# A change to a kernel

A Trainium2 kernel in raw Bass. Each change is traced through the code before it is run; then its result is given, and at the end why.

## The inputs

From the reference program:

~~~python
kernel_name = 'mk_decoder_preln_d1_seqx_r4_e86fe8'
~~~

The reference program's inputs, by name, type and shape:

~~~text
x: float32 [16, 256, 512]
fside_S2_0: float32 [256]
ctx_2048: float32 [16, 256, 512]
L0_attn_w_qkv: float32 [1536, 512]
L0_attn_w_proj: float32 [512, 512]
L0_xattn_k: float32 [32, 512]
L0_ffn_gate_w: float32 [512, 1536]
L0_ffn_up_w: float32 [512, 1536]
L0_ffn_down_w: float32 [1536, 512]
L0_ffn_gate_scale: float32 [1536]
L0_ffn_up_scale: float32 [1536]
L0_ffn_down_scale: float32 [512]
~~~

## The kernel

This version passes the check below. Parts that the changes do not touch are left out, as marked.

~~~python
from contextlib import ExitStack
import concourse.bass as bass
from concourse import mybir
# ... lines 4 to 9 stand in the diff
AXIS = mybir.AxisListType
P = 128
RMAX = bass.bass_isa.ReduceOp.max
EPS = 1e-5
ROUND = 1.5 * 2.0 ** 23
MASKED = -1e30
FP8_STEP = 1.5 * 2.0 ** 20
# ... lines 17 to 21 left out
    def wait_ge(self, sem, value):
        if value > self.seen.get(sem, 0):
            self.eng.wait_ge(sem, value)
            self.seen[sem] = value
# ... lines 26 to 44 left out
def decoder_kernel(nc, x, skip, ctx_in, w_qkv, w_proj, k_turned, w_gate, w_up, w_down,
                   gate_scale, up_scale, down_scale, x1_dram, wq8_dram, out):
    V, S, G, T, Y = nc.vector, nc.scalar, nc.gpsimd, nc.tensor, nc.sync
    B, N, C = x.shape
    HEADS, D = 16, C // 16
    CB = C // P
    NT = N // P
    M_HEADS, M_POS = k_turned.shape[0], N // k_turned.shape[0]
# ... lines 53 to 65 left out
    NX, NPACK, NP = 8, 3, 3
    HIGH_ON_ACT = (1, 2, 3, 4, 5, 6, 7)
    with ExitStack() as ctx:
# ... lines 69 to 72 left out
        def signal(name):
            return ctx.enter_context(nc.semaphore(name))
        def signals(name, n):
            return [signal(f"{name}{i}") for i in range(n)]
# ... lines 77 to 84 left out
        skips = sb(ctx, "skips", [P, M_HEADS, M_POS], F32)
        GROUP = 4
# ... lines 87 to 99 left out
        x_sb = [q(f"x_sb{i}", [P, NT, C], F32) for i in range(NX)]
# ... lines 101 to 136 left out
        GROUPS = M_HEADS // GROUP
        MT = B * M_POS
        L = C
        LB = L // P
        HALF = MT * M_POS // 2
        HB = B // 2
# ... lines 143 to 148 left out
        wg = q("wg", [P, CB, INNER], F16)
        wu = q("wu", [P, CB, INNER], F16)
        wd = q("wd", [P, IB, C], F16)
        down_bc = q("down_bc", [P, C], F32)
        c_sb = q("c_sb", [P, L], F32)
        hankel = q("hankel", [P, L], F32)
        toep = [q(f"toep{i}", [P, L], F32) for i in range(2)]
# ... lines 156 to 161 stand in the diff
        c_skip = q("c_skip", [P, LB, MT], F32)
        kv_all = [q(f"kv{i}", [P, LB, B, M_POS, M_POS], F32) for i in range(2)]
        kv = [kv_all[i // LB][:, i % LB] for i in range(2 * LB)]
        kv_sum = q("kv_sum", [P, B, M_POS, M_POS], F32)
# ... lines 166 to 172 stand in the diff
        fnl = q("fnl", [P, GROUP, C], F16)
        fT = q("fT", [P, CB, 2, GN], F16)
        sil = [q(f"sil{i}", [P, GN], F32) for i in range(2)]
        fu = [q(f"fu{i}", [P, GN], F32) for i in range(2)]
        fuH = q("fuH", [P, IB, GN], F16)
        fuL = [q(f"fuL{i}", [P, GN], F16) for i in range(IB - 4)]
        with ExitStack() as down_prep:
            d_raw = [sb(down_prep, f"d_raw{i}", [P, C], F32) for i in range(2)]
            d_pow = [sb(down_prep, f"d_pow{i}", [P, C], F32) for i in range(2)]
        fuL += [q(f"fuL{i}", [P, GN], F16) for i in range(IB - 4, IB)]
        yo = [q(f"yo{i}", [P, C], F32) for i in range(2)]
        x1_head = x1_dram.rearrange("(b h i) c -> h b i c", h=M_HEADS, i=M_POS)
        out_head = out.rearrange("b (h i) c -> h b i c", h=M_HEADS)
        ctx_head = ctx_in.rearrange("b (h i) c -> h b i c", h=M_HEADS)
# ... lines 187 to 193 stand in the diff
        xmax_done, c_done, inv_done = signal("xmax"), signal("c"), signal("inv")
        xround_done, diag_done = signal("xround"), signal("diag")
        cbc_pe, cbc_done, xqT_pe, xqT_done = signal("cbc_pe"), signal("cbc"), signal("xqT_pe"), signal("xqT")
        wsum_done, wtot_pe, wscale_done = signal("wsum"), signal("wtot_pe"), signal("wscale")
        score_scale_done = signal("score_scale")
        wround_done, tern_done, wtr_pe = signal("wround"), signal("tern"), signal("wtr_pe")
        wT_act, wT_dve = signal("wT_act"), signal("wT_dve")
        tab_pe, tab_done = signal("tab_pe"), signal("tab")
        qk_pe, qk_scaled, qk_high, qk_low = signal("qk_pe"), signal("qk_scaled"), signal("qk_high"), signal("qk_low")
        packed = signals("packed", NPACK)
# ... lines 204 to 210 left out
        o_sum, o_round, c2_done = signal("o_sum"), signal("o_round"), signal("c2")
        oqT_pe, oqT_done = signal("oqT_pe"), signal("oqT")
        proj_pe, x1_done = signal("proj_pe"), signal("x1")
        fw_in, fw_stored = signals("fw_in", 2), signal("fw_stored")
        fw_mask, fw_pow_done, fw_scaled, fw_added, fw_taken = (signal("fw_mask"), signal("fw_pow"), signal("fw_scaled"),
                                                               signal("fw_added"), signal("fw_taken"))
        m_xin, m_cin, m_tin = signals("m_xin", GROUP), signal("m_cin"), signal("m_tin")
# ... lines 218 to 223 stand in the diff
        m_own, m_sh, m_shc = signal("m_own"), signal("m_sh"), signal("m_shc")
        m_y, m_zm, m_z, m_o, m_x2 = signal("m_y"), signal("m_zm"), signal("m_z"), signal("m_o"), signal("m_x2")
        gate_up_in, down_in = signal("gate_up_in"), signal("down_in")
        d_in = signals("d_in", 2)
        d_pow_done, d_added, d_taken = signal("d_pow"), signal("d_added"), signal("d_taken")
        mx_done, mall_done, bound_done = signal("mx"), signal("mall"), signal("bound")
        f_var, f_rstd, f_shift, f_n, f_nh, f_nl = (signal("f_var"), signal("f_rstd"), signal("f_shift"),
# ... lines 231 to 234 left out
        f_stored = signals("f_stored", 2)
# ... lines 236 to 293 left out
        def x1_stored_but_two(w):
            for b in range(B - NX, B - 2):
                w.wait_ge(x1_out[b % NX], 16 * (b // NX + 1))
        def x1_stored(w, t):
            x1_stored_but_two(w)
            w.wait_ge(x1_last[t], 32)
# ... lines 300 to 307 left out
        HEAD_STEPS = 2 * LB
# ... lines 309 to 312 left out
        MIX_STEPS = M_HEADS * HEAD_STEPS
# ... lines 314 to 318 left out
        def row_bank(n):
            if n < 2 * LB * GROUP:
                return (y_bank + gu_tiles + [shared_bank])[n % 6]
            return y_bank[n % 2]
        def n_shared(h, s):
            return SHARED_STEPS * (h - SHARED_FROM) + s + 1
        def row_of(h, s):
            return SHARED_ROWS[s // 2]
        SCALE_DOWN_AT = 20
        def groups(g, begin, steps):
            for gi in range(GROUPS):
# ... lines 330 to 337 stand in the diff
        def down_block(g, at):
            ib, k = divmod(g - DOWN_AT - at, DOWN_PACE)
            return ib if k == 0 and 0 <= ib < IB else None
        def on_gpsimd(h):
            return 1 <= h < GROUP
        def kv_counts(heads):
            more = sum(2 for h in range(heads) if on_gpsimd(h))
# ... lines 345 to 350 left out
        def tensor_program(tensor):
# ... lines 352 to 473 left out
            def turn_c(h, banks):
                bank = banks.take(("cT", h), w, (m_cT, h + 1))
                w.wait_ge(m_cin, 16 * (h + 1))
                for lb in range(LB):
                    made = T.transpose(bank[:, lb * P:(lb + 1) * P], c_sb[:, lb * P:(lb + 1) * P], ident[:])
                made.then_inc(m_ctr, 1)
# ... lines 480 to 496 left out
            for t in STEPS:
# ... lines 498 to 503 left out
                for b, k in batches(t, FINISH, 14):
# ... lines 505 to 509 left out
                    elif b == B - 2:
# ... lines 511 to 514 left out
                    elif k == 0:
# ... lines 516 to 520 left out
                for b, k in project_steps(t):
                    if k < 4:
                        multiply_qk(b, k)
                    elif k in V_AT:
# ... lines 525 to 534 left out
                if t == PREFETCHED_AT:
                    turn_c(0, misc1)
            misc2.freed[:] = misc1.freed[:2]
            w.wait_ge(*misc1.freed[2])
            w.wait_ge(max_done, B * PAIRS)
            def turn_v(h):
                bank = misc2.take(("vT", h), w, (m_vT, h + 1))
                w.wait_ge(m_v, h + 1)
                for lb in range(LB):
# ... lines 544 to 550 stand in the diff
            def tap(h, d):
                return toep[h % 2][:, d * P:(d + 1) * P]
            def keys_values(h, kb, half):
                w.wait_ge(*kv_made(h, kb))
                return kv[LB * (h % 2) + kb][:, half * HB:(half + 1) * HB, :, :].rearrange("p b j i -> p (b j i)")
            def mix_shared(h, s):
                part, half = divmod(s, 2)
                w.wait_ge(m_kvs, 3 * (h - SHARED_FROM) + part + 1)
                w.wait_ge(m_zm, 2 * LB * GROUP)
                w.wait_ge(m_shc, n_shared(h, s) - 1)
                T.matmul(shared_bank[:], tap(h, (2, 0, 1)[part]),
                         (kv_sum, kv12, kv_sum)[part][:, half * HB:(half + 1) * HB, :, :].rearrange("p b j i -> p (b j i)"),
                         start=True, stop=True).then_inc(m_sh, 1)
            def mix(h, s):
                lb, half, n = row_of(h, s), s % 2, 2 * LB * h + s
                to = row_bank(n)[:]
                w.wait_ge(m_toep, h + 1)
                if h >= GROUP:
                    w.wait_ge(m_zm, n - 1)
                elif n >= 6:
                    w.wait_ge(m_zm, n - 5)
# ... lines 572 to 574 left out
                elif lb == 0:
                    made = T.matmul(to, tap(h, 0), keys_values(h, 0, half), start=True, stop=True)
                elif lb == 2:
                    w.wait_ge(m_own, 2 * (h - SHARED_FROM) + 1)
                    made = T.matmul(to, toep_own[:, 0, :], keys_values(h, 1, half), start=True, stop=True)
                elif lb == 1:
# ... lines 581 to 586 left out
            def turn_back(h):
                bank = misc2.take(("o", h), w, (m_x2, h + 1))
                w.wait_ge(m_oc, h + 1)
                for lb in range(LB):
                    made = T.transpose(bank[:, lb * P:(lb + 1) * P], oT[h % 2][:, lb, :], ident[:])
# ... lines 592 to 628 left out
            gu.freed[:] = [(m_zm, 2 * LB * GROUP)] * 3
# ... lines 630 to 632 left out
            for g in range(ALL_STEPS):
                h, s = divmod(g, HEAD_STEPS)
                if g < MIX_STEPS:
# ... lines 636 to 638 left out
                if g == MIX_STEPS or (1 <= h < M_HEADS and s == back_at(h)):
# ... lines 640 to 647 left out
                    else:
                        t, second = DOWN_ORDER[u - 2 * IB]
                        down(gi, t, second == 1)
                if h < M_HEADS - 1:
                    prepare(h + 1, s)
        def vector_program(vector):
            w = Waits(vector)
# ... lines 655 to 661 stand in the diff
                for t in range(NT):
                    chain.wait()
                    chain.step(V.bn_stats(stats[:, t, :], xs[:, t, :]))
                    chain.wait()
                    made = V.bn_aggr(sm[:, 2 * t:2 * t + 2], stats[:, t, :])
                    if t < NT - 1:
                        chain.step(made)
                made.then_inc(stats_done, 1)
            def max_in(b):
# ... lines 671 to 673 left out
                V.tensor_reduce(out=sm[:, 8:10], in_=xn[:], op=ALU.max, axis=AXIS.X, apply_absolute_value=True).then_inc(xmax_done, 1)
# ... lines 675 to 678 left out
            def magnitude(i):
                w.wait_ge(wraw_in[i], 16)
                V.tensor_reduce(out=wsums[:, i:i + 1], in_=wraw[i][:], op=ALU.add, axis=AXIS.XY,
                                apply_absolute_value=True).then_inc(wsum_done, 1)
            def weight_scale(n, at, use):
                w.wait_ge(wtot_pe, use + 1)
                bank = misc1.of["wtot", use]
                chain.step(V.tensor_reduce(out=ws[:, at:at + 1], in_=bank[:, 0:n], op=ALU.add, axis=AXIS.X))
                chain.wait()
                chain.step(V.tensor_scalar(ws[:, at:at + 1], ws[:, at:at + 1], 1.0 / (n * C * C), EPS, ALU.mult, ALU.max))
# ... lines 689 to 702 left out
            def scale_qk(b, g2):
# ... lines 704 to 709 left out
                V.tensor_tensor(qkt[n % 3][:], bank[:].rearrange("p (g n) -> p g n", g=2),
                                cbc[b % 2][:].unsqueeze(1).broadcast_to([P, 2, N]), ALU.mult).then_inc(qk_scaled, 1)
            def split_v(b, t):
# ... lines 713 to 718 left out
                V.tensor_scalar(vHL[b % 3][:, t, :, 0:D], bank[:].rearrange("p (h d) -> p h d", h=HEADS),
                                small[b % 4][:, 12 + t:13 + t], None, ALU.mult).then_inc(v_high, 1)
                w.wait_ge(v_high, n + 1)
                V.scalar_tensor_tensor(out=vHL[b % 3][:, t, :, VW:VW + D], in0=bank[:].rearrange("p (h d) -> p h d", h=HEADS),
                                       scalar=small[b % 4][:, 12 + t:13 + t], in1=vHL[b % 3][:, t, :, 0:D],
                                       op0=ALU.mult, op1=ALU.subtract).then_inc(v_low, 1)
            def take_max(n):
                b, p = divmod(n, PAIRS)
                w.wait_ge(s_pe, n + 1)
                V.tensor_reduce(out=blockmax[b % 2][:, p, :], in_=s_qk[:, 0:6, :], op=ALU.max, axis=AXIS.X,
                                negate=True).then_inc(max_done, 1)
            def join_max(use):
# ... lines 731 to 736 left out
                V.tensor_reduce(out=nm[:, 1, 0:H_HEADS], in_=bm[:, :, 0:4].rearrange("p a (h m) -> p a h m", m=2),
                                op=ALU.min, axis=AXIS.X)
                V.tensor_reduce(out=nm[:, 0, 0:H_HEADS], in_=bm[:, :, 4:6].unsqueeze(3),
                                op=ALU.min, axis=AXIS.X).then_inc(negmax_done, 1)
# ... lines 741 to 749 left out
            def finish(b, k):
# ... lines 751 to 753 left out
                if k == 0:
# ... lines 755 to 757 left out
                    chain.step(V.tensor_tensor(raw[:, 0, :, 0:D], raw[:, 0, :, 0:D], raw[:, 0, :, VW:VW + D], ALU.add))
                elif k == 1:
# ... lines 760 to 763 left out
                    V.tensor_tensor(o_sb[:, :, 0:C].rearrange("p t (h d) -> p t h d", d=D), oraw[b % 2][:, :, :, 0:D], rl.unsqueeze(3).broadcast_to([P, NT, HEADS, D]),
                                    ALU.mult).then_inc(o_mult, 1)
                elif k == 2:
# ... lines 767 to 769 left out
                    V.tensor_reduce(out=am, in_=o_sb[:], op=ALU.max, axis=AXIS.X, apply_absolute_value=True).then_inc(omax_done, 1)
                elif k == 3:
# ... lines 772 to 777 left out
            def add_out(b, t):
                xs, c2 = x_sb[b % NX], osmalls[b % 2][:, NT * 3:NT * 4]
                w.wait_ge(proj_pe, out_count(b, t))
                V.scalar_tensor_tensor(out=xs[:, t, :], in0=misc1.of["proj", b, t][:], scalar=c2[:, t:t + 1],
                                       in1=xs[:, t, :], op0=ALU.mult, op1=ALU.add).then_inc(x1_done, 1)
            def finish_last():
# ... lines 784 to 789 left out
                chain.step(V.tensor_tensor(raw[:, 0, :, 0:D], raw[:, 0, :, 0:D], raw[:, 0, :, VW:VW + D], ALU.add))
# ... lines 791 to 793 left out
                for t in range(NT):
                    if t == 1:
                        w.wait_ge(o_sum, B)
                    V.tensor_tensor(o_sb[:, t, 0:C].rearrange("p (h d) -> p h d", d=D), raw[:, t, :, 0:D],
                                    rl[:, t, :].unsqueeze(2).broadcast_to([P, HEADS, D]), ALU.mult).then_inc(o_mult, 1)
                    w.wait_ge(o_mult, b + t + 1)
                    V.tensor_reduce(out=am[:, t:t + 1], in_=o_sb[:, t, :], op=ALU.max, axis=AXIS.X,
# ... lines 801 to 823 left out
            def weight_bound():
                chain.step(V.tensor_reduce(out=mx[:, 0:2], in_=wmax[:], op=ALU.max, axis=AXIS.X))
                w.wait_ge(tab_done, 1)
                chain.wait()
                V.tensor_reduce(out=mx[:, 2:4], in_=cols[:, 0:2 * IB].rearrange("p (m b) -> p m b", m=2), op=ALU.max,
                                axis=AXIS.X, apply_absolute_value=True).then_inc(mx_done, 1)
# ... lines 830 to 837 left out
            chain.step(V.tensor_tensor(ws[:, 4:5], ws[:, 0:1], ws[:, 0:1], ALU.mult))
            chain.wait()
            V.tensor_scalar(ws[:, 4:5], ws[:, 4:5], SCORE_SCALE, None, ALU.mult).then_inc(score_scale_done, 1)
# ... lines 841 to 851 left out
            chain.step(V.tensor_tensor(ws[:, 5:6], ws[:, 0:1], ws[:, 2:3], ALU.mult))
# ... lines 853 to 855 left out
            chain.step(V.tensor_scalar(o_sb[:, :, C], ones[:, 0:NT], ws[:, 1:2], EPS, ALU.mult, ALU.mult))
            w.wait_ge(tab_pe, 1)
            V.tensor_copy(cols[:], misc1.of["tab"][:, 0:2 * IB]).then_inc(tab_done, 1)
            for t in STEPS:
# ... lines 860 to 866 left out
                for b, k in batches(t, FINISH, 14):
                    if b < B - 1:
                        finish(b, k)
                    elif k == 0:
# ... lines 871 to 876 left out
                for b, k in batches(t, NORM_AT, LOAD_AHEAD + 11, 2):
                    if k == LOAD_AHEAD:
                        stats_in(b)
                    elif k == LOAD_AHEAD + 4:
                        max_in(b)
                    elif k == LOAD_AHEAD + 5:
# ... lines 883 to 893 left out
            def prepare(h, k):
                xs, sm = x_grp[h // GROUP % 3][:, h % GROUP, :], mstat[h % 2]
                mean, var, rstd, shift = (sm[:, 6 + j:7 + j] for j in range(4))
                if k == 0:
# ... lines 898 to 906 left out
                    V.tensor_scalar(rstd, var, EPS, None, ALU.add).then_inc(m_var, 1)
                elif k == 1:
                    w.wait_ge(m_rstd, h + 1)
                    V.scalar_tensor_tensor(out=shift, in0=mean, scalar=-1.0, in1=rstd, op0=ALU.mult,
                                           op1=ALU.mult).then_inc(m_shift, 1)
                if k in (4, 5) and not on_gpsimd(h):
                    lb = k - 4
                    w.wait_ge(m_cT, h + 1)
                    w.wait_ge(m_vT, h + 1)
                    if h >= 2:
                        w.wait_ge(m_y, 2 * LB * (h - 1))
                    V.tensor_tensor(
                        kv[LB * (h % 2) + lb][:],
                        vT[:, lb, :].rearrange("p (b i) -> p b i", b=B).unsqueeze(2).broadcast_to([P, B, M_POS, M_POS]),
                        cT[h % 2][:, lb, :].rearrange("p (b j) -> p b j", b=B).unsqueeze(3).broadcast_to([P, B, M_POS, M_POS]),
                        ALU.mult).then_inc(m_kv, 1)
            def sum_skip(h):
                w.wait_ge(m_kvk, h + 1)
# ... lines 925 to 934 stand in the diff
                own = slice(half * HB * M_POS, (half + 1) * HB * M_POS)
                w.wait_ge(m_y, n + 1)
                w.wait_ge(m_cT, h + 1)
                bank = row_bank(n)
                y = bank[:].rearrange("p (b j i) -> p b j i", b=HB, i=M_POS)
                weight = cT[h % 2][:, lb, own].rearrange("p (b i) -> p b i", b=HB).unsqueeze(2).broadcast_to([P, HB, M_POS, M_POS])
                if h >= SHARED_FROM and lb > 0:
                    for step, part in enumerate({1: (1, 2), 2: (0, 1), 3: (0, 2)}[lb]):
                        w.wait_ge(m_shc, n_shared(h, 2 * part + half))
# ... lines 944 to 955 stand in the diff
                V.tensor_tensor(xs, misc2.of["o", h][:], xs, ALU.add).then_inc(m_x2, 1)
            def fuse(gi, ib):
                n = IB * gi + ib
                w.wait_ge(f_silu, n + 1)
                w.wait_ge(f_gu, 2 * n + 2)
                w.wait_ge(bound_done, 1)
                if n >= 2:
                    w.wait_ge(f_fl, n - 1)
                V.scalar_tensor_tensor(out=fu[n % 2][:], in0=gu.of["gu", gi, ib, 1][:], scalar=us[:, ib:ib + 1],
                                       in1=sil[n % 2][:], op0=ALU.mult, op1=ALU.mult).then_inc(f_fuse, 1)
            def norm(gi, k):
# ... lines 967 to 969 left out
                if k in (0, 1):
# ... lines 971 to 978 left out
                    if k == 1:
                        chain.wait()
                        V.tensor_scalar(rstd, mv[:, 1::2], EPS, None, ALU.add).then_inc(f_var, 1)
                elif k == 2:
                    w.wait_ge(f_rstd, gi + 1)
                    V.scalar_tensor_tensor(out=shift, in0=mv[:, 0::2], scalar=-1.0, in1=rstd, op0=ALU.mult,
                                           op1=ALU.mult).then_inc(f_shift, 1)
            def unit(gi, u):
                if 2 <= u <= 2 * IB and u % 2 == 0:
                    fuse(gi, u // 2 - 1)
                if u - 1 in DOWN_END:
# ... lines 990 to 995 left out
                    V.tensor_tensor(yo[n % 2][:], gu.of["down", gi, t][:], down_bc[:], ALU.mult).then_inc(f_y, 1)
            def down_weights(ib):
# ... lines 998 to 1003 left out
                V.tensor_scalar(pw[:], pw[:], FP8_MIN_NORMAL, FP8_STEP, ALU.max, ALU.mult).then_inc(d_pow_done, 1)
            def fuse_bound():
                w.wait_ge(mall_done, 1)
                chain.step(V.tensor_tensor(bound[:], mall[:, 0:2], mall[:, 2:4], ALU.mult))
                chain.wait()
                chain.step(V.scalar_tensor_tensor(out=bound[:, 0:1], in0=bound[:, 0:1], scalar=4.0 * C * C, in1=bound[:, 1:2],
                                                  op0=ALU.mult, op1=ALU.mult))
# ... lines 1011 to 1015 left out
                chain.step(V.tensor_scalar(bound[:, 0:1], bound[:, 0:1], 2.0 ** -14, None, ALU.mult))
# ... lines 1017 to 1019 left out
                chain.step(V.tensor_scalar(us, us, bound[:, 1:2], None, ALU.mult))
            def scale_down():
                w.wait_ge(down_in, 16)
                chain.wait()
                V.tensor_scalar(down_bc[:], down_bc[:], bound[:, 0:1], None, ALU.mult).then_inc(bound_done, 1)
            for k in range(PREPARE_STEPS):
                prepare(0, k)
                if k == 0:
                    w.wait_ge(c2_done, B + 1)
                    add_out(B - 1, 1)
                if k == 1:
                    fuse_bound()
            part1_done(w)
            for g in range(ALL_STEPS):
# ... lines 1034 to 1041 stand in the diff
                    add_mixed(h - 1)
                for gi, u in groups(g, UNIT_AT, UNIT_STEPS):
                    unit(gi, u)
                for gi, k in groups(g, GROUP_NORM_AT, NORM_STEPS):
                    norm(gi, k)
                if h < M_HEADS - 1:
                    prepare(h + 1, s)
# ... lines 1049 to 1052 left out
        def scalar_program(scalar):
            w = Waits(scalar)
            def moments(b):
                sm = small[b % 4]
                w.wait_ge(stats_done, b + 1)
                S.activation(sm[:, 4:6], sm[:, 1:2 * NT:2], ACT.Copy, bias=EPS)
                S.activation(sm[:, 14:16], sm[:, 0:2 * NT:2], ACT.Copy, scale=-1.0).then_inc(var_done, 1)
            def step_in(b):
                sm = small[b % 4]
                w.wait_ge(xmax_done, b + 1)
                S.activation(sm[:, 12:14], sm[:, 8:10], ACT.Copy, scale=1.0 / 127.0).then_inc(c_done, 1)
            def normalise(b):
                xs, sm = x_sb[b % NX], small[b % 4]
# ... lines 1066 to 1068 left out
                for t in range(NT):
                    made = S.activation(xn[:, t, 0:C], xs[:, t, :], ACT.Identity, bias=sm[:, 6 + t:7 + t], scale=sm[:, 4 + t:5 + t])
                made.then_inc(xn_done, 1)
            def round_in(b, t):
# ... lines 1073 to 1076 left out
                S.activation(xn[:, t, 0:C], xn[:, t, 0:C], ACT.Copy, bias=ROUND, scale=sm[:, 10 + t:11 + t]).then_inc(xround_done, 1)
            def diagonal(b):
# ... lines 1079 to 1083 left out
                for t in range(NT):
                    made = S.activation(diag[:, t, :], ident[:], ACT.Copy, scale=sm[:, 12 + t:13 + t])
                made.then_inc(diag_done, 1)
            def copy_c(b):
# ... lines 1088 to 1090 left out
                S.activation(cbc[b % 2][:], misc1.of["cbc", b][:, 0:N], ACT.Copy).then_inc(cbc_done, 1)
            def copy_xqT(b, j):
# ... lines 1093 to 1096 left out
                S.activation(xqT[b % 3][:, 2 * j:2 * j + 2, :], src, ACT.Copy, bias=-ROUND).then_inc(xqT_done, 1)
            def round_weights(i):
# ... lines 1099 to 1101 left out
                S.activation(wraw[i][:], wraw[i][:], ACT.Copy, bias=ROUND, scale=ws[:, 2 * use + 1:2 * use + 2]).then_inc(wround_done, 1)
            def copy_weights(i):
                dst, o_first = (wqkvT, i * C) if i < 3 else (wprojT, 0)
                for ob in range(0, WB, 2):
                    w.wait_ge(wtr_pe, WB * i + ob + 1)
                    src = misc1.of["wT", i, ob][:].bitcast(BF16)[:, 0:CB * P].rearrange("p (c o) -> p c o", c=CB)
                    S.activation(dst[:, :, o_first + ob * P:o_first + (ob + 1) * P], src, ACT.Copy).then_inc(wT_act, 1)
            def high_qk(b, g2):
# ... lines 1110 to 1113 left out
                S.activation(qkhl[b % 2][:, qk, 0, g0:g0 + 2, :], qkt[n % 3][:], ACT.Copy).then_inc(qk_high, 1)
            def high_max(use):
# ... lines 1116 to 1119 left out
                S.activation(nmT[use % 2][0:32, :], misc1.of["mT", use][0:32, 0:N], ACT.Copy).then_inc(mT_high, 1)
            def exponentials(n):
# ... lines 1122 to 1125 left out
                S.activation(pT[n % NP][:], s_kq[:, 0:6, :], ACT.Exp, scale=ws[:, 4:5]).then_inc(exp_done, 1)
            def high_part(n):
# ... lines 1128 to 1130 left out
                S.activation(pH[n % NP][:], pT[n % NP][:], ACT.Copy).then_inc(high_act, 1)
            def weighed(n):
# ... lines 1133 to 1137 left out
                S.activation(oraw[b % 2][:, :, 2 * p:2 * p + 2, :], acc, ACT.Copy).then_inc(pv_out, 1)
            def finish(b, k):
                osmall = osmalls[b % 2]
                am, step, inv, c2 = (osmall[:, NT * j:NT * (j + 1)] for j in range(4))
                if k == 3:
# ... lines 1143 to 1145 left out
                    S.activation(step, am, ACT.Copy, scale=1.0 / 127.0).then_inc(ostep_done, 1)
                for t in range(NT):
                    if k == OUT_ROUND_AT[t]:
                        w.wait_ge(oscale_done, b + 1)
                        S.activation(o_sb[:, t, 0:C], o_sb[:, t, 0:C], ACT.Copy, bias=ROUND, scale=inv[:, t:t + 1]).then_inc(o_round, 1)
                if k == OUT_ROUND_AT[1]:
# ... lines 1152 to 1154 left out
                    S.activation(c2, step, ACT.Copy, scale=ws[:, 5:6]).then_inc(c2_done, 1)
# ... lines 1156 to 1158 left out
            def copy_oqT(b, t):
# ... lines 1160 to 1163 left out
                S.activation(oqT[:, :, t * P:(t + 1) * P], src, ACT.Copy, bias=-ROUND).then_inc(oqT_done, 1)
            def finish_last():
# ... lines 1166 to 1170 left out
                for t in range(NT):
                    w.wait_ge(omax_done, b + t + 1)
                    S.activation(step[:, t:t + 1], am[:, t:t + 1], ACT.Copy, scale=1.0 / 127.0).then_inc(ostep_done, 1)
                    w.wait_ge(oscale_done, b + t + 1)
                    S.activation(o_sb[:, t, 0:C], o_sb[:, t, 0:C], ACT.Copy, bias=ROUND, scale=inv[:, t:t + 1]).then_inc(o_round, 1)
# ... lines 1176 to 1180 left out
                    S.activation(c2[:, t:t + 1], step[:, t:t + 1], ACT.Copy, scale=ws[:, 5:6]).then_inc(c2_done, 1)
                copy_oqT(b, 1)
            def scale_piece(n):
                w.wait_ge(fw_pow_done, n + 1)
                S.activation(fw_pow[n % 2][:], fw_pow[n % 2][:], ACT.Copy, scale=FP8_STEP).then_inc(fw_scaled, 1)
            def turn_taps(h):
                w.wait_ge(m_tin, 16 * (h + 1))
                if h >= 2:
                    w.wait_ge(m_y, 2 * LB * (h - 1))
                S.activation(toep[h % 2][:], hankel[:, ::-1], ACT.Copy).then_inc(m_toep, 1)
            def copy_cT(h, banks):
                w.wait_ge(m_ctr, h + 1)
                if h >= 2:
                    w.wait_ge(m_z, 2 * LB * (h - 1))
                    w.wait_ge(m_ck, h - 1)
                S.activation(cT[h % 2][:].rearrange("p a b -> p (a b)"), banks.of["cT", h][:], ACT.Copy).then_inc(m_cT, 1)
            S.dma_start(rows_s[0:IB, :], gate_scale.rearrange("(b p) -> b p", p=P)).then_inc(rows_in, 16)
            S.dma_start(rows_s[IB:2 * IB, :], up_scale.rearrange("(b p) -> b p", p=P)).then_inc(rows_in, 16)
            S.dma_start(skips[:].rearrange("p h i -> p (h i)"), skip.rearrange("(o n) -> o n", o=1).broadcast_to([P, N])).then_inc(skips_in, 16)
# ... lines 1200 to 1227 left out
            for t in STEPS:
# ... lines 1229 to 1234 left out
                for b, k in batches(t, FINISH, 14):
                    if b < B - 1:
                        finish(b, k)
                    elif k == 0:
# ... lines 1239 to 1267 left out
                    copy_cT(0, misc1)
            scored(w)
            def prepare(h, k):
                if k == 0 and h > 0:
                    turn_taps(h)
                elif k == 2:
                    xs, sm = x_grp[h // GROUP % 3][:, h % GROUP, :], mstat[h % 2]
# ... lines 1275 to 1281 stand in the diff
                    if h > 0:
# ... lines 1283 to 1288 stand in the diff
                    w.wait_ge(m_zm, 2 * LB * (h - 1) + (4 if s // 2 == 1 else 6) + s % 2 + 1)
                S.activation(shared[s][:], shared_bank[:], ACT.Copy).then_inc(m_shc, 1)
            def silu(gi, ib):
                n = IB * gi + ib
                w.wait_ge(f_gu, 2 * n + 1)
                w.wait_ge(tab_done, 1)
                if n >= 2:
                    w.wait_ge(f_fuse, n - 1)
                S.activation(sil[n % 2][:], gu.of["gu", gi, ib, 0][:], ACT.Silu, scale=gs[:, ib:ib + 1]).then_inc(f_silu, 1)
            def high_fu(gi, ib):
# ... lines 1299 to 1302 left out
                S.activation(fuH[:, ib, :], fu[n % 2][:], ACT.Copy).then_inc(f_fh, 1)
            def norm(gi, k):
                sm = fstat[gi % 2]
                rstd, shift = sm[:, 6 + 2 * GROUP:6 + 3 * GROUP], sm[:, 6 + 3 * GROUP:6 + 4 * GROUP]
                if k in (2, 3):
                    for t in (2 * (k - 2), 2 * (k - 2) + 1):
# ... lines 1309 to 1312 left out
                        S.activation(fn[n % 2][:], x_grp[gi % 3][:, t, :], ACT.Identity, bias=shift[:, t:t + 1],
# ... lines 1314 to 1317 left out
                        S.activation(fnh[:, t, :], fn[n % 2][:], ACT.Copy).then_inc(f_nh, 1)
                elif k in (5, 6) and gi == GROUPS - 1:
                    for cb in (2 * (k - 5), 2 * (k - 5) + 1):
# ... lines 1321 to 1324 left out
                        S.activation(fT[:, cb, :, :], src, ACT.Copy).then_inc(f_T, 1)
# ... lines 1326 to 1336 left out
            for g in range(ALL_STEPS):
                h, s = divmod(g, HEAD_STEPS)
                if SHARED_FROM <= h < M_HEADS and s < SHARED_STEPS:
                    copy_shared(h, s)
                for gi, u in groups(g, UNIT_AT, UNITS):
                    unit(gi, u)
                for gi, k in groups(g, GROUP_NORM_AT, NORM_STEPS):
# ... lines 1344 to 1349 stand in the diff
            G.memset(ident[:], 0.0).then_inc(const_done, 1)
            w.wait_ge(const_done, 1)
            G.affine_select(out=ident[:], in_=ident[:], compare_op=ALU.not_equal, fill=1.0, base=0,
                            pattern=[[-1, P]], channel_multiplier=1).then_inc(const_done, 1)
            G.memset(ones[:], 1.0).then_inc(const_done, 1)
            G.memset(minus_half[:], -0.5).then_inc(const_done, 1)
            G.memset(xn[:, :, C], EPS).then_inc(const_done, 1)
# ... lines 1357 to 1374 left out
            def power_in(b):
# ... lines 1376 to 1380 left out
                G.tensor_tensor(sm[:, 6:8], sm[:, 14:16], sm[:, 4:6], ALU.mult).then_inc(shift_done, 1)
# ... lines 1382 to 1394 left out
            def sum_parts(b):
                raw = oraw[b % 2]
                w.wait_ge(pv_out, PAIRS * (b + 1))
                G.tensor_tensor(raw[:, 1, :, 0:D], raw[:, 1, :, 0:D], raw[:, 1, :, VW:VW + D], ALU.add).then_inc(o_sum, 1)
            def add_piece(n):
                w.wait_ge(fw_scaled, n + 1)
                G.tensor_tensor(fw_raw[n % 2][:], fw_raw[n % 2][:], fw_pow[n % 2][:], ALU.add).then_inc(fw_added, 1)
# ... lines 1402 to 1435 left out
            def prepare(h, k):
# ... lines 1437 to 1442 left out
                if k == 6 and h >= SHARED_FROM:
# ... lines 1444 to 1446 left out
                    G.tensor_tensor(kv_sum[:], block(h, 0), block(h, 1), ALU.add).then_inc(m_kvs, 1)
                if k == 7:
                    make_kv(h, 2)
            def block(h, lb):
                return kv[LB * (h % 2) + lb][:]
            def make_kv(h, lb):
                w.wait_ge(m_cT, h + 1)
                w.wait_ge(m_vT, h + 1)
                if h >= 2:
                    w.wait_ge(m_y, 2 * LB * (h - 1))
                G.tensor_tensor(
                    block(h, lb),
                    vT[:, lb, :].rearrange("p (b i) -> p b i", b=B).unsqueeze(2).broadcast_to([P, B, M_POS, M_POS]),
                    cT[h % 2][:, lb, :].rearrange("p (b j) -> p b j", b=B).unsqueeze(3).broadcast_to([P, B, M_POS, M_POS]),
                    ALU.mult).then_inc(m_kvp, 1)
            def make_own(h):
                taps = toep[h % 2][:].rearrange("p (d c) -> p d c", d=LB)
                w.wait_ge(m_toep, h + 1)
                w.wait_ge(m_y, 2 * LB * h)
                chain.step(G.tensor_tensor(toep_own[:, 0:2, :], taps[:, 0:2, :], taps[:, 2:3, :].broadcast_to([P, 2, P]), ALU.add))
                chain.wait()
                G.tensor_tensor(toep_own[:, 0:2, :], taps[:, 1::2, :], toep_own[:, 0:2, :], ALU.subtract).then_inc(m_own, 1)
            def within(h, s):
                if s == 0 and h >= SHARED_FROM:
# ... lines 1471 to 1475 left out
                    G.tensor_tensor(kv12[:], block(h, 1), block(h, 2), ALU.add).then_inc(m_kvs, 1)
                if s == 1:
                    make_kv(h, 3)
                if s == 2 and h >= SHARED_FROM:
                    w.wait_ge(m_sh, n_shared(h, 1))
                    G.tensor_tensor(kv_sum[:], block(h, 0), block(h, 2), ALU.add).then_inc(m_kvs, 1)
                if s == 3:
                    if h >= SHARED_FROM:
                        taps = toep[h % 2][:].rearrange("p (d c) -> p d c", d=LB)
                        G.tensor_tensor(toep_own[:, 2, :], taps[:, 0, :], taps[:, 1, :], ALU.add).then_inc(m_own, 1)
                    diagonal = kv_all[h % 2][:].rearrange("p l b j i -> p (l b) (j i)")[:, :, ::M_POS + 1]
# ... lines 1487 to 1490 left out
                        w.wait_ge(m_g, h)
                    G.tensor_tensor(kv_skip[:], diagonal, skips[:, h:h + 1, :].broadcast_to([P, LB * B, M_POS]),
                                    ALU.mult).then_inc(m_kvk, 1)
            def spread_skip(h):
                w.wait_ge(m_g, h + 1)
                if h > 0:
# ... lines 1497 to 1502 stand in the diff
                if ib >= IB - 4:
                    w.wait_ge(d_taken, IB)
                G.tensor_tensor(fuL[ib][:], fu[n % 2][:], fuH[:, ib, :], ALU.subtract).then_inc(f_fl, 1)
            def norm(gi, k):
                if k == 1:
                    rstd = fstat[gi % 2][:, 6 + 2 * GROUP:6 + 3 * GROUP]
                    w.wait_ge(f_var, gi + 1)
                    G.tensor_tensor(rstd, rstd, minus_half[:, 0:GROUP], ALU.pow).then_inc(f_rstd, 1)
                elif k in (3, 4):
# ... lines 1512 to 1517 left out
            def unit(gi, u):
# ... lines 1519 to 1522 left out
                if u - 2 in DOWN_END:
# ... lines 1524 to 1526 left out
                    G.tensor_tensor(yo[n % 2][:], yo[n % 2][:], x_grp[gi % 3][:, t, :], ALU.add).then_inc(f_out, 1)
            def down_weights(ib):
                raw, pw = d_raw[ib % 2], d_pow[ib % 2]
                w.wait_ge(d_pow_done, ib + 1)
                G.tensor_tensor(raw[:], raw[:], pw[:], ALU.add).then_inc(d_added, 1)
                w.wait_ge(d_added, ib + 1)
                G.tensor_tensor(wd[:, ib, :], raw[:], pw[:], ALU.subtract).then_inc(d_taken, 1)
            for k in range(PREPARE_STEPS):
                prepare(0, k)
            part1_done(w)
            for g in range(ALL_STEPS):
# ... lines 1538 to 1543 stand in the diff
                    unit(gi, u)
                for gi, k in groups(g, GROUP_NORM_AT, NORM_STEPS):
                    norm(gi, k)
                if h < M_HEADS - 1:
                    prepare(h + 1, s)
                if (ib := down_block(g, 1)) is not None:
                    down_weights(ib)
        def sync_program(sync):
            w = Waits(sync)
# ... lines 1553 to 1559 stand in the diff
                w.wait_ge(qk_high, 4 * (b + 1))
                w.wait_ge(qk_low, 4 * (b + 1))
                if b >= NPACK:
                    w.wait_ge(st_pe, PAIRS * (b - NPACK + 1))
                for r in range(R):
                    for j in range(4):
                        q_part, k_part = j // 2, j % 2
                        Y.dma_start(pack[j * D:(j + 1) * D, :, r, :, :],
                                    hl[r * D:(r + 1) * D, q_part:3 + k_part:2 + k_part - q_part, :, :]).then_inc(packed[b % NPACK], 16)
            def store_half(b, t):
                w.wait_ge(x1_done, out_count(b, t))
                Y.dma_start(x1_dram[b * N + t * P:b * N + (t + 1) * P, :], x_sb[b % NX][:, t, :]).then_inc(x1_last[t], 16)
            def store_x1(b):
                w.wait_ge(x1_done, 2 * (b + 1))
                Y.dma_start(x1_dram[b * N:(b + 1) * N, :].rearrange("(t p) c -> p t c", p=P),
                            x_sb[b % NX][:]).then_inc(x1_out[b % NX], 16)
            def load_piece(n):
# ... lines 1577 to 1579 left out
                cb, o = divmod(at, INNER // PIECE)
                wT_ready(w, 3)
                if n >= 2:
                    w.wait_ge(fw_taken, n - 1)
                Y.dma_start(fw_raw[n % 2][:], (w_gate, w_up)[m][cb * P:(cb + 1) * P, o * PIECE:(o + 1) * PIECE]).then_inc(fw_in[n % 2], 16)
            def store_piece(n):
                m, at = divmod(n, PIECES // 2)
# ... lines 1587 to 1593 stand in the diff
                turned = bass.AP(tensor=k_turned.tensor, offset=h * k_turned.shape[1], ap=[[1, P], [1, L]])
                Y.dma_start(hankel[:], turned).then_inc(m_tin, 16)
            load_x(0)
            qkv_view = w_qkv.rearrange("(g t p) c -> g p t c", p=P, t=WB)
            for i in range(3):
                Y.dma_start(wraw[i][:], qkv_view[i]).then_inc(wraw_in[i], 16)
            load_x(1)
            Y.dma_start(wraw[3][:], w_proj.rearrange("(g t p) c -> g p t c", p=P, t=WB)[0]).then_inc(wraw_in[3], 16)
# ... lines 1602 to 1626 left out
            def load_first(h):
                x1_stored_but_two(w)
                Y.dma_start(x_grp[0][0:(B - 2) * M_POS, h, :], x1_head[h, 0:B - 2]).then_inc(m_xin[h], 16)
            def load_rows(b, h):
                w.wait_ge(x1_done, out_count(b, 0))
                Y.dma_start(x_grp[0][b * M_POS:(b + 1) * M_POS, h, :],
                            x_sb[b % NX][h * M_POS:(h + 1) * M_POS, 0, :]).then_inc(m_xrows[h], 16)
            def load_x1(h):
                gi = h // GROUP
                x1_stored(w, h * M_POS // P)
                if h % GROUP == 0 and gi >= 3:
                    w.wait_ge(f_out, GROUP * (gi - 2))
                Y.dma_start(x_grp[gi % 3][:, h % GROUP, :], x1_head[h]).then_inc(m_xin[h % GROUP], 16)
# ... lines 1640 to 1643 left out
            def gate_up_load(k):
                m, cb = divmod(k, CB)
                n = INNER // PIECE
                Y.dma_start((wg, wu)[m][:, cb, :].rearrange("p (n c) -> p n c", c=PIECE),
                            wq8[m, cb * n:(cb + 1) * n].rearrange("n p c -> p n c")).then_inc(gate_up_in, 16)
            def down_load(ib):
                if ib >= 2:
                    w.wait_ge(d_taken, ib - 1)
                Y.dma_start(d_raw[ib % 2][:], w_down[ib * P:(ib + 1) * P, :]).then_inc(d_in[ib % 2], 16)
            def turn_fn(gi, t):
                w.wait_ge(f_nl, GROUP * gi + t + 1)
                if gi > 0:
# ... lines 1656 to 1661 stand in the diff
                Y.dma_start(out_head[n], yo[n % 2][:]).then_inc(f_stored[n % 2], 16)
            for h in range(2):
                load_first(h)
            for b in (B - 2, B - 1):
                for h in range(2):
                    load_rows(b, h)
            for t in range(NT):
                for b in (B - 2, B - 1):
                    store_half(b, t)
            load_taps(1)
            load_ctx(1)
            part1_done(w)
            Y.dma_start(down_bc[:], down_scale.rearrange("(o c) -> o c", o=1).broadcast_to([P, C])).then_inc(down_in, 16)
            for g in range(ALL_STEPS):
# ... lines 1676 to 1681 stand in the diff
                    down_load(0)
                    down_load(1)
                if (ib := down_block(g, 1)) is not None and ib + 2 < IB:
                    down_load(ib + 2)
                for gi, k in groups(g, GROUP_NORM_AT, NORM_STEPS):
                    if k in (3, 4) and gi < GROUPS - 1:
                        turn_fn(gi, 2 * (k - 3))
# ... lines 1689 to 1692 left out
            for i in range(2):
                w.wait_ge(f_stored[i], 16 * (M_HEADS // 2))
# ... lines 1695 to 1722 left out
~~~

## The check

Each version is built for the chip and then run in the instruction-level simulator with its race detector on. The run must end, and the outputs must be finite and agree with the reference within bounds. A version can fail by a data race, a semaphore race, a deadlock, NaN or inf, wrong values, a read of memory that it has not written, or a refusal by the build. The simulator fills memory that was never written with NaN and refuses most reads of bytes that still belong to an earlier tile. The race detector takes semaphore waits and drains, with what follows from them, as order. Queue order serves between TensorE's matmuls and transposes, except in the row-tile case below; on another engine it does not order a compute instruction's write after an earlier compute instruction's read, whatever the distance. It also counts as data races, when nothing orders them, two engines on one PSUM bank and 32-partition quadrant, reads included; two matmuls from different row tiles of one tiling mode into one bank and quadrant; and two Pool instructions in which different Q7 cores both read or both write the same 16 partitions, the cores being counted from each operand's start partition. A wait on an engine's compute instruction covers its earlier compute instructions. Most reads of SBUF or PSUM bytes last written under another tensor's name are refused, padding included.

## Change 1, to the kernel above

~~~diff
--- before.py
+++ after.py
@@ -4,6 +4,7 @@
 F32 = mybir.dt.float32
 F16 = mybir.dt.float16
 BF16 = mybir.dt.bfloat16
+I16 = mybir.dt.int16
 I32 = mybir.dt.int32
 ALU = mybir.AluOpType
 ACT = mybir.ActivationFunctionType
@@ -156,6 +157,7 @@
         cT = [q(f"cT{i}", [P, LB, MT], F32) for i in range(2)]
         x_grp = [q(f"x_grp{i}", [P, GROUP, C], F32) for i in range(3)]
         v_sb = q("v_sb", [P, L], F32)
+        planes = q("planes", [P, 2, L], I16)
         vT = q("vT", [P, LB, MT], F32)
         kv_skip = q("kv_skip", [P, LB * B, M_POS], F32)
         g_skip = q("g_skip", [P, LB * B], F32)
@@ -166,7 +168,7 @@
         kv12 = q("kv12", [P, B, M_POS, M_POS], F32)
         shared = [q(f"shared{i}", [P, HALF], F32) for i in range(6)]
         toep_own = q("toep_own", [P, 3, P], F32)
-        z = [q(f"z{i}", [P, HB, M_POS, M_POS], F32) for i in range(2)]
+        z = q("z", [P, HB, M_POS, M_POS], F32)
         oT = [q(f"oT{i}", [P, LB, MT], F32) for i in range(2)]
         fn = [q(f"fn{i}", [P, C], F32) for i in range(2)]
         fnh = q("fnh", [P, GROUP, C], F16)
@@ -187,7 +189,7 @@
         const_done = signal("const_done")
         C_IDENT, C_BASE, C_PART1, C_ONCE = 2, 7, 16, 21
         rows_in = signal("rows_in")
-        x_in, x1_out, x1_last = signals("x_in", NX), signals("x1_out", NX), signals("x1_last", NT)
+        x_in, x1_out, x1_last = signals("x_in", 4), signals("x1_out", NX), signals("x1_last", NT)
         wraw_in = signals("wraw_in", 4)
         vec_step, act_step, pool_step = signal("vec_step"), signal("act_step"), signal("pool_step")
         stats_done, var_done, shift_done, xn_done = signal("stats"), signal("var"), signal("shift"), signal("xn")
@@ -218,6 +220,7 @@
         m_xrows = signals("m_xrows", 2)
         m_toep, m_var, m_rstd, m_shift, m_v = (signal("m_toep"), signal("m_var"), signal("m_rstd"),
                                                signal("m_shift"), signal("m_v"))
+        m_csplit, m_cturned = signal("m_csplit"), signal("m_cturned")
         m_ctr, m_cT, m_vtr, m_vT = signal("m_ctr"), signal("m_cT"), signal("m_vtr"), signal("m_vT")
         m_kvk, m_g, m_ck, m_oc, skips_in = signal("m_kvk"), signal("m_g"), signal("m_ck"), signal("m_oc"), signal("skips_in")
         m_kv, m_kvp, m_kvs = signal("m_kv"), signal("m_kvp"), signal("m_kvs")
@@ -330,8 +333,11 @@
                 k = g - begin - gi * GROUP_STEPS
                 if 0 <= k < steps:
                     yield gi, k
+        C_TURNED_FROM = 2
+        def words(tile):
+            return tile.bitcast(I16).rearrange("p (n s) -> p n s", s=2)
         def back_at(h):
-            return 4 if h < GROUP else 2
+            return 4 if h < GROUP else 3
         DOWN_AT, DOWN_PACE = 3, 3
         def turned(n):
             return 16 * 2 * GROUP * n
@@ -544,7 +550,7 @@
                     made = T.transpose(bank[:, lb * P:(lb + 1) * P], v_sb[:, lb * P:(lb + 1) * P], ident[:])
                 made.then_inc(m_vtr, 1)
             def prepare(h, k):
-                if k == 2 and h > 0:
+                if k == 2 and 0 < h < C_TURNED_FROM:
                     turn_c(h, misc2)
                 if k == 3:
                     turn_v(h)
@@ -655,7 +661,7 @@
             chain = Chain(w, vec_step)
             def stats_in(b):
                 xs, sm = x_sb[b % NX], small[b % 4]
-                w.wait_ge(x_in[b % NX], 16 * (b // NX + 1))
+                w.wait_ge(x_in[b % 4], 16 * (b // 4 + 1))
                 if b >= 4:
                     w.wait_ge(v_low, 2 * (b - 3))
                     w.wait_ge(diag_done, b - 3)
@@ -925,10 +931,6 @@
                 if h > 0:
                     w.wait_ge(m_ck, h)
                 V.tensor_reduce(out=g_skip[:], in_=kv_skip[:], op=ALU.add, axis=AXIS.X).then_inc(m_g, 1)
-            def add_skip(h):
-                w.wait_ge(m_ck, h + 1)
-                w.wait_ge(m_z, 2 * LB * (h + 1))
-                V.tensor_tensor(oT[h % 2][:], oT[h % 2][:], c_skip[:], ALU.add).then_inc(m_oc, 1)
             def weigh_sum(n):
                 h, s = divmod(n, 2 * LB)
                 lb, half = row_of(h, s), s % 2
@@ -944,12 +946,13 @@
                         op = ALU.subtract if lb == 1 and step == 0 else ALU.add
                         chain.step(V.tensor_tensor(bank[:], shared[2 * part + half][:], bank[:], op))
                         chain.wait()
-                V.tensor_tensor(z[n % 2][:], y, weight, ALU.mult).then_inc(m_zm, 1)
+                w.wait_ge(m_z, n)
+                V.tensor_tensor(z[:], y, weight, ALU.mult).then_inc(m_zm, 1)
                 w.wait_ge(m_zm, n + 1)
                 if h >= 2:
                     w.wait_ge(m_o, h - 1)
                 V.tensor_reduce(out=oT[h % 2][:, lb, own].rearrange("p (b j) -> p b j", b=HB),
-                                in_=z[n % 2][:], op=ALU.add, axis=AXIS.X).then_inc(m_z, 1)
+                                in_=z[:], op=ALU.add, axis=AXIS.X).then_inc(m_z, 1)
             def add_mixed(h):
                 xs = x_grp[h // GROUP % 3][:, h % GROUP, :]
                 w.wait_ge(m_o, h + 1)
@@ -1034,8 +1037,6 @@
                 h, s = divmod(g, HEAD_STEPS)
                 if 0 < g <= MIX_STEPS:
                     weigh_sum(g - 1)
-                if g == MIX_STEPS or (s == 1 and 1 <= h < M_HEADS):
-                    add_skip(h - 1)
                 if s == 6 and h < M_HEADS:
                     sum_skip(h)
                 if g == MIX_STEPS or (1 <= h < M_HEADS and s == back_at(h)):
@@ -1275,7 +1276,9 @@
                     w.wait_ge(m_shift, h + 1)
                     w.wait_ge(m_vtr, h)
                     S.activation(v_sb[:], xs, ACT.Identity, bias=sm[:, 9:10], scale=sm[:, 8:9]).then_inc(m_v, 1)
-                    if h > 0:
+                    if h >= C_TURNED_FROM:
+                        join_c(h)
+                    elif h > 0:
                         copy_cT(h, misc2)
                 elif k == 3:
                     w.wait_ge(m_vtr, h + 1)
@@ -1283,6 +1286,17 @@
                         w.wait_ge(m_kv, kv_counts(h)[0])
                         w.wait_ge(m_kvp, kv_counts(h)[1])
                     S.activation(vT[:].rearrange("p a b -> p (a b)"), misc2.of["vT", h][:], ACT.Copy).then_inc(m_vT, 1)
+            def split_c(h):
+                w.wait_ge(m_cin, 16 * (h + 1))
+                if h > C_TURNED_FROM:
+                    w.wait_ge(m_cturned, 16 * (h - C_TURNED_FROM))
+                S.activation(planes[:].rearrange("p s n -> p n s"), words(c_sb[:]), ACT.Copy).then_inc(m_csplit, 1)
+            def join_c(h):
+                w.wait_ge(m_cturned, 16 * (h - C_TURNED_FROM + 1))
+                w.wait_ge(m_z, 2 * LB * (h - 1))
+                w.wait_ge(m_ck, h - 1)
+                S.activation(words(cT[h % 2][:].rearrange("p a b -> p (a b)")),
+                             c_sb[:].bitcast(I16).rearrange("p (s n) -> p n s", s=2), ACT.Copy).then_inc(m_cT, 1)
             def copy_shared(h, s):
                 w.wait_ge(m_sh, n_shared(h, s))
                 if h > SHARED_FROM:
@@ -1344,6 +1358,8 @@
                     norm(gi, k)
                 if h < M_HEADS - 1:
                     prepare(h + 1, s)
+                if s == 6 and C_TURNED_FROM <= h + 2 < M_HEADS:
+                    split_c(h + 2)
         def gpsimd_program(gpsimd):
             w = Waits(gpsimd)
             chain = Chain(w, pool_step)
@@ -1497,6 +1513,10 @@
                     w.wait_ge(m_oc, h)
                 G.tensor_tensor(c_skip[:].rearrange("p l (b j) -> p (l b) j", b=B), cT[h % 2][:].rearrange("p l (b j) -> p (l b) j", b=B),
                                 g_skip[:].unsqueeze(2).broadcast_to([P, LB * B, M_POS]), ALU.mult).then_inc(m_ck, 1)
+            def add_skip(h):
+                w.wait_ge(m_ck, h + 1)
+                w.wait_ge(m_z, 2 * LB * (h + 1))
+                G.tensor_tensor(oT[h % 2][:], oT[h % 2][:], c_skip[:], ALU.add).then_inc(m_oc, 1)
             def low_fu(gi, ib):
                 n = IB * gi + ib
                 w.wait_ge(f_fh, n + 1)
@@ -1538,6 +1558,8 @@
                 h, s = divmod(g, HEAD_STEPS)
                 if h < M_HEADS:
                     within(h, s)
+                if g == MIX_STEPS or (s == 1 and 1 <= h < M_HEADS):
+                    add_skip(h - 1)
                 if s == 7 and h < M_HEADS:
                     spread_skip(h)
                 for gi, u in groups(g, UNIT_AT, UNIT_STEPS):
@@ -1553,7 +1575,7 @@
             def load_x(b):
                 if b >= NX:
                     w.wait_ge(x1_out[b % NX], 16 * (b // NX))
-                Y.dma_start(x_sb[b % NX][:], x[b].rearrange("(t p) c -> p t c", p=P)).then_inc(x_in[b % NX], 16)
+                Y.dma_start(x_sb[b % NX][:], x[b].rearrange("(t p) c -> p t c", p=P)).then_inc(x_in[b % 4], 16)
             def pack_qk(b):
                 pack = packs[b % NPACK]
                 hl = qkhl[b % 2][:].rearrange("p q l g n -> p (q l) g n")
@@ -1587,7 +1609,10 @@
                 w.wait_ge(fw_taken, n + 1)
                 Y.dma_start(wq8[m, at], fw_out[:]).then_inc(fw_stored, 16)
             def load_ctx(h):
-                w.wait_ge(m_ctr, h)
+                if h <= C_TURNED_FROM:
+                    w.wait_ge(m_ctr, h)
+                else:
+                    w.wait_ge(m_cT, h)
                 Y.dma_start(c_sb[:], ctx_head[h]).then_inc(m_cin, 16)
             def load_taps(h):
                 w.wait_ge(m_toep, h)
@@ -1656,6 +1681,10 @@
                     w.wait_ge(f_gu, 2 * IB * gi)
                 for part, src in ((0, fnh), (1, fnl)):
                     Y.dma_start(fT[:, :, part, t * P:(t + 1) * P], src[:, t, :], transpose=True).then_inc(f_turned, 16)
+            def turn_c(h):
+                w.wait_ge(m_csplit, h - C_TURNED_FROM + 1)
+                Y.dma_start(c_sb[:].bitcast(BF16).rearrange("p (g n) -> p g n", n=P),
+                            planes[:].bitcast(BF16).rearrange("p s n -> p (s n)"), transpose=True).then_inc(m_cturned, 16)
             def store_out(gi, t):
                 n = GROUP * gi + t
                 w.wait_ge(f_out, n + 1)
@@ -1676,6 +1705,8 @@
                 h, s = divmod(g, HEAD_STEPS)
                 if s == 4 and h + 2 < M_HEADS:
                     prepare(h + 2)
+                if s == 7 and C_TURNED_FROM <= h + 2 < M_HEADS:
+                    turn_c(h + 2)
                 if g < 2 * CB:
                     gate_up_load(g)
                 if g == max(DOWN_AT - 3, 0):
~~~

### Trace

1. Hunks in order.
- `I16` is added.
- New SBUF tile `planes` [128, 2, L] int16.
- `z` goes from two tiles to one.
- `x_in` goes from NX = 8 semaphores to 4; `x_sb` keeps 8 slots.
- New semaphores `m_csplit`, `m_cturned`.
- `C_TURNED_FROM = 2`, helper `words`; `back_at` gives 3 instead of 2 for h ≥ 4.
- TensorE `turn_c` in `prepare` runs only for h = 1.
- `stats_in` waits `x_in[b % 4] >= 16 * (b // 4 + 1)`.
- VectorE `add_skip` and its call are removed.
- `weigh_sum` uses the single `z` and gains `w.wait_ge(m_z, n)`.
- ScalarE gains `split_c` (c_sb to planes, at s == 6 for h + 2) and `join_c` (c_sb to cT, at k == 2).
- GpSimd gains `add_skip` and its call.
- `load_x` increments `x_in[b % 4]`.
- `load_ctx` waits `m_cT >= h` for h > 2.
- Sync `turn_c`: DMA transpose from planes to c_sb at s == 7.

2. Sizes. `kv_all` is [P, LB, B, M_POS, M_POS], and `MT = B * M_POS` is the partition count of `ctx_head[h]`, so 128. `row_bank` tiles hold HALF = MT·M_POS/2 fp32. With a 512-column bank, M_POS = 8 and B = 16. `turn_c` fills one bank with LB·128 columns, and rows `lb` reach 3, so LB = 4, C = L = 512, HEAD_STEPS = 8. NT = 2 gives N = 256 and M_HEADS = 32. `planes` takes 2 KiB per partition; one `z` tile (8·8·8·4 = 2 KiB) is dropped, so the space is level.

3. The `x_in` semaphores. Before, each slot had its own semaphore, and load b ≥ 8 waited on `x1_out[b % 8]`, which follows the use of load b − 8. Now loads 0, 4, 8, 12 all add 16 to `x_in[0]`. `stats_in(0)` waits for 16, `stats_in(4)` for 32, `stats_in(8)` for 48. Is load 4 issued only after the wait of `stats_in(0)` has passed? Inside `load_x`, the only wait is `if b >= NX`, so loads 4 to 7 wait on nothing there. Load 8 waits on `x1_out[0] >= 16`, which covers batch 0 and not `stats_in(4)` directly. The Trainium skill, DMA: Bandwidth & Descriptors, states that two DMAs in flight on one semaphore can fill each other's count, so a wait for 16 may pass on a mix of both.

4. What could order load b + 4 after `stats_in(b)`? Only other waits on the sync queue ahead of it. The vector loop calls `stats_in(b)` at `k == LOAD_AHEAD`, so loads run LOAD_AHEAD steps ahead of their statistics. `pack_qk(b)` waits `qk_high >= 4 * (b + 1)`, which follows `stats_in(b)` through the normalise and matmul chain. `store_x1(b)` waits `x1_done`, later still. The slot count of 8 covers the long life of `x_sb` up to `store_x1`, not necessarily a deep prefetch. If the sync loop issues `pack_qk(b)` before `load_x(b + 4)`, the sharing is ordered; if load b + 4 comes first, it is a semaphore race. The sync loop (lines 1602 to 1626) and LOAD_AHEAD are left out. The printed lines hold no closing wait and do not show the failure either.

5. Single `z`. The write for step n waits `m_z >= n`, the reduce of step n − 1, which is the last read of `z`. For n = 0 the wait is skipped with no earlier reader. The reduce waits `m_zm >= n + 1`. Both directions are covered.

6. `add_skip` on GpSimd. It waits `m_ck >= h + 1` (own write of `c_skip`) and `m_z >= 8(h + 1)` (all reduces into `oT[h % 2]`). `spread_skip(h)` waits `m_oc >= h` before rewriting `c_skip`; `add_skip(h − 1)` stands at s = 1, ahead of s = 7 in the same queue, so that wait is reachable. All operands are SBUF starting at partition 0. `turn_back(h)` waits `m_oc`; the next write of `oT` waits `m_o >= h − 1`. For a cycle: GpSimd at (h, 1) needs `weigh_sum(8h − 1)`, issued by VectorE at (h, 0), which needs the mixes of head h − 1 and other work of that head or an earlier one. `make_kv(h, 3)` is issued before it. No cycle appears. The removed VectorE waits on `m_ck` and `m_z` guarded only that add; VectorE's own `sum_skip` keeps `m_ck >= h`.

7. The c_sb chain for h = 2. `load_ctx(2)` at sync step (0, 4) waits `m_ctr >= 2`, the PE `turn_c(1)` at (0, 2). `split_c(2)` at (0, 6) waits `m_cin >= 48`. Sync `turn_c(2)` at (0, 7) waits `m_csplit >= 1`, so the read of `c_sb` ends before the DMA overwrites it. `join_c(2)` at (1, 2) waits `m_cturned >= 16` and brings `m_cT` to 3.

8. h = 3 and h = 31. `load_ctx(3)` at (1, 4) waits `m_cT >= 3`, which is `join_c(2)`. `split_c(3)` waits `m_cin >= 64` and `m_cturned >= 16`, so the DMA read of `planes` is done. `turn_c(3)` waits `m_csplit >= 2`. For h = 31: `load_ctx` waits `m_cT >= 31`, the split waits 16·29, the join waits 16·30, and 30 transposes are issued. Each transpose follows a split that waited on the previous one, so `m_cturned` has one DMA in flight. `join_c` keeps the `m_z` and `m_ck` waits of `copy_cT`.

9. Layout and legality. The split writes planes[p, s, n] = half s of word n. The transpose gives out[q, g, p] = in[p, 128g + q] with g = 4s + lb, the same 3-D form as `turn_fn`: 2-byte dtype, SBUF destination, 128 partitions. Flat index is 512s + 128·lb + p, so the join's `"p (s n) -> p n s"` puts half s into word 128·lb + p of `cT`, matching the PE result. ScalarE computes in fp32, which holds every int16 exactly. All transposes are issued from the sync queue, one stream. Low halves viewed as bf16 can carry NaN bit patterns; a DMA only moves them, and the Trainium skill does not say whether a finiteness check sees them.

10. `misc2` banks. With `turn_c` gone for h ≥ 2, each head takes two tiles, "vT" and "o", released by `m_vT` and `m_x2` through `take`. For h ≥ 4, at s = 3 TensorE runs `turn_back(h − 1)` then `turn_v(h + 1)`. `add_mixed` moves with `back_at` on VectorE too. `turn_v` needs `m_v` from ScalarE at k = 2, issued before `join_c` waits. `take` is left out; its waits name only the releases of tiles taken before.

11. Weighing. Steps 5 to 10 close on quoted waits. Two points stay open: the four shared `x_in` semaphores, and NaN patterns in the bf16 view. The first would be met earliest, as a semaphore race, but it depends on an order of `load_x` and `pack_qk` that is not printed. No printed line makes a failure certain. The riskiest new access on the printed lines is the DMA overwrite of `c_sb`, closed by `w.wait_ge(m_csplit, h - C_TURNED_FROM + 1)`. The forecast is a pass, with a semaphore race as the main alternative.

Verdict before the run: it passes the check (chance of passing: 56 in 100).

### Result

The version produced NaN or inf.

~~~text
NonfiniteError: planes has 243 nan elements, 0.185394287109375%
~~~

## Trying a fix

Step 9 named this risk and step 11 left it open: `turn_c` reads `planes` through `bitcast(BF16)`. The message's 243 of 128·1024 elements is 0.1854%, near the 256 low halves expected with an all-ones exponent. The transpose needs a 2-byte view without NaN patterns.

~~~diff
--- before.py
+++ after.py
@@ -1684,6 +1684,6 @@
             def turn_c(h):
                 w.wait_ge(m_csplit, h - C_TURNED_FROM + 1)
-                Y.dma_start(c_sb[:].bitcast(BF16).rearrange("p (g n) -> p g n", n=P),
-                            planes[:].bitcast(BF16).rearrange("p s n -> p (s n)"), transpose=True).then_inc(m_cturned, 16)
+                Y.dma_start(c_sb[:].bitcast(I16).rearrange("p (g n) -> p g n", n=P),
+                            planes[:].rearrange("p s n -> p (s n)"), transpose=True).then_inc(m_cturned, 16)
             def store_out(gi, t):
                 n = GROUP * gi + t
~~~

Both sides of the transpose become int16, the type that `split_c` writes and `join_c` reads, so the halves are moved as integers and no pattern is a NaN. Sizes, strides and waits stay the same. The main risk is a build that takes only bf16 or fp16 for a DMA transpose, which the Trainium skill's DMA page lists. Chance of passing: 66 in 100.

The patched version passed the check.

The run confirms that the build takes an int16 DMA transpose and that the simulator accepts it; the patched version was not run on a chip. The patch moves the same bytes under another dtype, so the program does the same as before and only the check is quiet. It gives up nothing of the change, and the printed lines show no other bf16 view of `planes`.

## Why change 1 failed

The run and the message together give the rule: the simulator refuses NaN in a DMA's source read under a float dtype, even when the DMA only moves it. Before the change TensorE turned `c_sb` as fp32, so no half word was viewed as a float. Neither version was run on a chip, so the runs show neither whether a chip's transpose would object to such patterns nor whether it takes int16.

The trace in hindsight. Step 9 reached the cause and let it go: "Low halves viewed as bf16 can carry NaN bit patterns; a DMA only moves them". It left open whether the finiteness check sees data that a DMA only moves, and it never counted the patterns. Of the 65536 16-bit patterns, 254 are bf16 NaN, so evenly spread low halves give about 254 in the first transpose, whatever the schedule. The check lists NaN or inf as a failure of its own, beside the finite outputs, and the passing kernel's `turn_fn` transposes genuine fp16 values, so it gave no cover.

Step 11 listed the point as open, ranked it below `x_in`, and forecast a pass. A condition almost certain to arise, with only the checker's reaction unknown, should have weighed more than a race resting on unprinted order. Its "Steps 5 to 10 close on quoted waits" was also too wide: step 7 rests on the sync program's `prepare` and step 10 on `take`, both left out, and no wait bears on the NaN patterns of step 9.

The four shared `x_in` semaphores of steps 3 and 4 also stand in the patched version and raised no race there; the lines that order them are left out. Step 4's "if load b + 4 comes first, it is a semaphore race" was too strict: another wait ahead of load b + 4 that follows the increments of load b would also make the sharing safe. The size of `planes` in step 2 agrees with the message, and the counts of steps 7 and 8 hold.

To carry over. When fp32 words are split into 16-bit halves for a DMA transpose, check the dtype under which each operand views them: a bf16 view of evenly spread low halves holds about 0.4 % NaN patterns, and this simulator refuses them even in a pure move.
